# A change to a kernel

A Trainium2 kernel in raw Bass. Each change is traced through the code before it is run; then its result is given, and at the end why.

## The inputs

From the reference program:

~~~python
kernel_name = 'mk_macaron_d1_jaxref_r8_30e8dd'
_drawn_inputs = setup_inputs
def setup_inputs(seed: int=0):
    np.random.seed(seed)
    _w = jnp.asarray
    def _L0_attn_setup():
        import jax, jax.numpy as jnp
        import numpy as np
        B, T, D = (4, 256, 128)
        NUM_HEADS, HEAD_DIM = (16, 64)
        ROPE_THETA = 10000.0
        def precompute_freqs_cis(dim, max_seq_len, theta=10000.0):
            inv_freq = 1.0 / theta ** (jnp.arange(0, dim, 2, dtype=jnp.float32) / dim)
            freqs = jnp.outer(jnp.arange(max_seq_len, dtype=jnp.float32), inv_freq)
            return (jnp.cos(freqs), jnp.sin(freqs))
        def apply_rotary_emb(x, cos, sin):
            c = cos[None, None, :, :]
            s = sin[None, None, :, :]
            x1, x2 = jnp.split(x.astype(jnp.float32), 2, axis=-1)
            return jnp.concatenate([x1 * c - x2 * s, x1 * s + x2 * c], axis=-1).astype(x.dtype)
        key = jax.random.key(seed)
        ks = jax.random.split(key, 5)
        scale = 1.0 / np.sqrt(D)
        return {'x': jax.random.normal(ks[0], (B, T, D), dtype=jnp.float32), 'wq': jax.random.normal(ks[1], (NUM_HEADS * HEAD_DIM, D), dtype=jnp.float32) * scale, 'wk': jax.random.normal(ks[2], (NUM_HEADS * HEAD_DIM, D), dtype=jnp.float32) * scale, 'wv': jax.random.normal(ks[3], (NUM_HEADS * HEAD_DIM, D), dtype=jnp.float32) * scale, 'wo': jax.random.normal(ks[4], (D, NUM_HEADS * HEAD_DIM), dtype=jnp.float32) * scale}
    _L0_attn_in = _L0_attn_setup()
    def _L0_ffn_setup():
        import jax, jax.numpy as jnp
        import numpy as np
        DIM = 128
        HIDDEN = 384
        SCALE = 1.0 / 127.0
        def _dequant(w_int, dtype):
            return w_int.astype(dtype) * jnp.asarray(SCALE, dtype)
        key = jax.random.key(seed)
        k_x, k_g, k_u, k_d = jax.random.split(key, 4)
        x = jax.random.normal(k_x, (4, 256, DIM), dtype=jnp.float32)
        w_gate = jax.random.randint(k_g, (HIDDEN, DIM), -127, 128, dtype=jnp.int32)
        w_up = jax.random.randint(k_u, (HIDDEN, DIM), -127, 128, dtype=jnp.int32)
        w_down = jax.random.randint(k_d, (DIM, HIDDEN), -127, 128, dtype=jnp.int32)
        return {'x': x, 'w_gate': w_gate, 'w_up': w_up, 'w_down': w_down}
    _L0_ffn_in = _L0_ffn_setup()
    _d = {'L0_attn_x': _L0_attn_in['x'], 'L0_attn_wq': _L0_attn_in['wq'], 'L0_attn_wk': _L0_attn_in['wk'], 'L0_attn_wv': _L0_attn_in['wv'], 'L0_attn_wo': _L0_attn_in['wo'], 'L0_ffn_w_gate': _L0_ffn_in['w_gate'], 'L0_ffn_w_up': _L0_ffn_in['w_up'], 'L0_ffn_w_down': _L0_ffn_in['w_down']}
    _x0 = _d['L0_attn_x']
    _d['L0_attn_x'] = jax.random.normal(jax.random.fold_in(jax.random.key(seed), 1), (4, 1024, 128), dtype=_x0.dtype)
    del _x0
    return _d
def setup_inputs(seed=0):
    import zlib
    import numpy as np
    out = dict(_drawn_inputs(seed))
    spreads = {}
    factors = {'L0_attn_wq': 8.0, 'L0_attn_wk': 8.0, 'L0_attn_wv': 8.0, 'L0_attn_wo': 8.0}
    for name, (base, spread) in spreads.items():
        noise = np.random.default_rng([zlib.crc32(name.encode()), seed]).standard_normal(out[name].shape)
        drawn = base * np.exp(spread * noise) if base else spread * noise
        out[name] = jnp.asarray(drawn.astype(out[name].dtype))
    for name, factor in factors.items():
        out[name] = (out[name] * factor).astype(out[name].dtype)
    return out
~~~

## The kernel

This version passes the check below. Parts that the changes do not touch are left out, as marked.

~~~python
import concourse.bass as bass
from concourse import mybir
from contextlib import ExitStack
F32 = mybir.dt.float32
F32R = mybir.dt.float32r
BF16 = mybir.dt.bfloat16
INT32 = mybir.dt.int32
ACT = mybir.ActivationFunctionType
ALU = mybir.AluOpType
AX = mybir.AxisListType
BATCH, SEQ, DIM = 4, 1024, 128
HEADS, HEAD_DIM, HIDDEN = 16, 64, 384
TOKENS = BATCH * SEQ
ROPE_THETA = 10000.0
EPS = 1e-5
DEQUANT = 1.0 / 127.0
SCORE_SCALE = HEAD_DIM ** -0.5
P = 128
CHUNK = 512
N_CHUNKS = TOKENS // CHUNK
FF_TILES = HIDDEN // P
PAIRS = HEADS // 2
ALL_PAIRS = BATCH * PAIRS
BLOCKS = SEQ // P
HALF = HEAD_DIM // 2
MASKED = -1e30
EXP_AND_LN = "natural_log_exp_and_others"
def some(count):
    return not isinstance(count, int) or count > 0
def settle(engine):
    engine.nop(nofuse=True)
def for_each(engine, count, body):
    body(0)
    if count > 1:
        with engine.Fori(1, count) as i:
            body(i)
def macaron_half(nc, tag, x, x_arrived, x_rest_arrived, weights, mean_of, eps_col, mem_a, mem_b, banks, xn_out, x_out, stored, prefetch):
    (gate_high, gate_low), (up_high, up_low), w_down = weights
    with ExitStack() as ctx:
        def sem(name):
            return ctx.enter_context(nc.semaphore(f"{tag}_{name}"))
        def sb(name, shape, dt=F32):
            return ctx.enter_context(nc.sbuf_tensor(f"{tag}_{name}", shape, dt))
        silu, hidden = [mem_a[:, u, :] for u in (0, 1)], [mem_a[:, u, :] for u in (2, 3)]
        xn_b, centred_b = [mem_a[:, u, :] for u in (4, 5)], [mem_a[:, u, :] for u in (6, 7)]
        centred_a, square_a, square_b, xn_a = (mem_b[:, u, :] for u in range(4))
        rstd_a, rstd_b = sb("rstd_a", [P, CHUNK]), sb("rstd_b", [P, CHUNK])
        xn_high = [sb(f"xn_high{u}", [P, CHUNK], F32R) for u in range(2)]
        xn_low = [sb(f"xn_low{u}", [P, CHUNK], F32R) for u in range(2)]
        gate, up, down, mean, var_a, var_b = banks[0:2], banks[2:4], banks[4], banks[5], banks[6], banks[7]
        mean_a_full, centred_a_done, square_a_done = sem("mean_a_full"), sem("centred_a_done"), sem("square_a_done")
        var_a_full, ln_a_done, rstd_a_done, xn_a_done = sem("var_a_full"), sem("ln_a_done"), sem("rstd_a_done"), sem("xn_a_done")
        high_done, low_done = sem("high_done"), sem("low_done")
        mean_b_full, centred_b_done, square_b_done = sem("mean_b_full"), sem("centred_b_done"), sem("square_b_done")
        var_b_full, ln_b_done, rstd_b_done, xn_b_done = sem("var_b_full"), sem("ln_b_done"), sem("rstd_b_done"), sem("xn_b_done")
        gate_full, up_full, silu_done, hidden_done, down_done = (sem(n) for n in (
            "gate_full", "up_full", "silu_done", "hidden_done", "down_done"))
        x_done = sem("x_done")
        norm_b = xn_out is not None
        K = FF_TILES
        PAIRS_OF_CHUNKS = N_CHUNKS // 2
        def cols(c):
            return bass.ds(c * CHUNK, CHUNK)
        def all_chunks(engine, chunk):
            for u in range(2):
                chunk(0, u, True, False)
# ... lines 67 to 71 left out
        with nc.Block() as block:
            @block.tensor
            def _(pe):
                def mean_a(c):
                    if some(c):
                        pe.wait_ge(centred_a_done, c)
                    nc.tensor.matmul(mean[:], mean_of[:], x[:, cols(c)], start=True, stop=True).then_inc(mean_a_full, 1)
                def variance_a(c):
                    pe.wait_ge(square_a_done, c + 1)
                    if some(c):
                        pe.wait_ge(ln_a_done, c)
                    nc.tensor.matmul(var_a[:], mean_of[:], square_a, start=True, stop=True).then_inc(var_a_full, 1)
                def mean_b(c, a_done):
                    pe.wait_ge(x_done, c + 1)
                    pe.wait_ge(centred_a_done, a_done)
                    nc.tensor.matmul(mean[:], mean_of[:], x[:, cols(c)], start=True, stop=True).then_inc(mean_b_full, 1)
                def variance_b(c):
                    pe.wait_ge(square_b_done, c + 1)
                    if some(c):
                        pe.wait_ge(ln_b_done, c)
                    nc.tensor.matmul(var_b[:], mean_of[:], square_b, start=True, stop=True).then_inc(var_b_full, 1)
                def product(out, high, low, u, k):
                    w = slice(k * P, (k + 1) * P)
# ... lines 95 to 97 left out
                def chunk(i, u, first, last):
# ... lines 99 to 117 left out
                    if not last:
                        if first and u == 0 and x_rest_arrived is not None:
                            pe.wait_ge(x_rest_arrived, 16)
                        if norm_b and not first:
                            pe.wait_ge(centred_b_done, c - 1)
# ... lines 123 to 134 left out
                if x_arrived is not None:
                    pe.wait_ge(x_arrived, 16)
                for c in range(2):
                    mean_a(c)
# ... lines 139 to 145 left out
            def _(act):
# ... lines 147 to 163 left out
                def rstd_of_b(c):
# ... lines 165 to 168 left out
                    act.wait_ge(ln_b_done, c + 1)
                    nc.scalar.activation(rstd_b[:], rstd_b[:], ACT.Exp, scale=-0.5).then_inc(rstd_b_done, 1)
                def chunk(i, u, first, last):
                    c = 2 * i + u
# ... lines 173 to 202 left out
            def _(dve):
                def centre_a(c):
                    dve.wait_ge(mean_a_full, c + 1)
                    if some(c):
                        dve.wait_ge(xn_a_done, c)
                    nc.vector.tensor_tensor(centred_a, x[:, cols(c)], mean[:], ALU.subtract).then_inc(centred_a_done, 1)
                def normalise_a(c, u, first):
                    dve.wait_ge(rstd_a_done, c + 1)
                    if some(c):
                        dve.wait_ge(low_done, c)
                    nc.vector.tensor_tensor(xn_a, centred_a, rstd_a[:], ALU.mult).then_inc(xn_a_done, 1)
                    dve.wait_ge(xn_a_done, c + 1)
                    if not first:
                        dve.wait_ge(up_full, K * (c - 1))
                    nc.vector.tensor_copy(xn_high[u][:], xn_a).then_inc(high_done, 1)
                    dve.wait_ge(high_done, c + 1)
                    nc.vector.tensor_tensor(xn_low[u][:], xn_a, xn_high[u][:].bitcast(F32), ALU.subtract).then_inc(low_done, 1)
                def centre_b(c, u):
                    dve.wait_ge(mean_b_full, c + 1)
                    if some(c - 1):
                        dve.wait_ge(xn_b_done, c - 1)
                    nc.vector.tensor_tensor(centred_b[u], x[:, cols(c)], mean[:], ALU.subtract).then_inc(centred_b_done, 1)
                def chunk(i, u, first, last):
                    c = 2 * i + u
                    def hidden_of(k):
                        n, m = K * c + k, K * u + k
                        dve.wait_ge(silu_done, n + 1)
                        dve.wait_ge(up_full, n + 1)
                        if not (first and m < 2):
                            dve.wait_ge(down_done, n - 1)
                        nc.vector.tensor_tensor(hidden[m % 2], silu[m % 2], up[m % 2][:], ALU.mult).then_inc(hidden_done, 1)
                    hidden_of(0)
                    if not last:
                        centre_a(c + 2)
                    hidden_of(1)
                    hidden_of(2)
                    if norm_b and not (first and u == 0):
                        centre_b(c - 1, 1 - u)
                    dve.wait_ge(down_done, K * (c + 1))
                    nc.vector.scalar_tensor_tensor(out=x[:, cols(c)], in0=down[:], scalar=0.5, in1=x[:, cols(c)],
                                                   op0=ALU.mult, op1=ALU.add).then_inc(x_done, 1)
                    if not last:
                        normalise_a(c + 2, u, False)
                if x_arrived is not None:
                    dve.wait_ge(x_arrived, 16)
                for c in range(2):
                    centre_a(c)
                    normalise_a(c, c, True)
                all_chunks(dve, chunk)
                if norm_b:
                    dve.wait_ge(x_done, N_CHUNKS)
                    centre_b(N_CHUNKS - 1, 1)
            if norm_b:
                @block.gpsimd
                def _(pool):
                    def body(i):
                        for u in range(2):
                            c = 2 * i + u
                            if some(i):
                                pool.wait_ge(stored[u], 16 * i)
                            pool.wait_ge(rstd_b_done, c + 1)
                            nc.gpsimd.tensor_tensor(xn_b[u], centred_b[u], rstd_b[:], ALU.mult).then_inc(xn_b_done, 1)
                    for_each(pool, PAIRS_OF_CHUNKS, body)
            @block.sync
            def _(sp):
                def body(i):
                    for u in range(2):
                        c = 2 * i + u
                        if norm_b:
                            sp.wait_ge(xn_b_done, c + 1)
                            sp.dma_start(xn_out[:, cols(c)], xn_b[u]).then_inc(stored[u], 16)
                        else:
                            sp.wait_ge(x_done, c + 1)
                            sp.dma_start(x_out[:, cols(c)], x[:, cols(c)]).then_inc(stored[u], 16)
                body(0)
                if prefetch is not None:
                    xn_cur, w_cur, w_pairs, loaded = prefetch
                    for u in range(2):
                        sp.wait_ge(stored[u], 16)
                    sp.dma_start(xn_cur[:, 0, :], xn_out[:, 0:SEQ]).then_inc(loaded[0], 16)
                    sp.dma_start(w_cur[:, 0, :], w_pairs[0]).then_inc(loaded[0], 16)
                with sp.Fori(1, PAIRS_OF_CHUNKS) as i:
                    body(i)
                if x_out is not None:
                    for u in range(2):
                        sp.wait_ge(stored[u], 16 * PAIRS_OF_CHUNKS)
def attention(nc, x, xn_dram, xn_stored, w_pairs, wo_pairs, xn_cur, w_cur, loaded, cos, sin, tables_arrived, constants,
              probs_mem, v_stage, banks):
    ones64, tri_mask, ident, ident16, mask16 = constants
    ctx = ExitStack()
    with ctx:
        def sb(name, shape, dt=F32):
            return ctx.enter_context(nc.sbuf_tensor(name, shape, dt))
        def sem(name):
            return ctx.enter_context(nc.semaphore(name))
        wo_cur = sb("wo_cur", [P, 2, DIM])
# ... lines 299 to 319 left out
        max_bank, proj_bank, norm_bank = banks[4:6], banks[6], banks[7]
        ahead_banks = banks[0:4]
# ... lines 322 to 327 left out
        proj_full, proj_free = sem("proj_full"), sem("proj_free")
# ... lines 329 to 336 left out
        STEPS = [(0, j) for j in (0, 1, 3, 2)] + [(1, j) for j in (0, 1, 7, 2, 6, 3, 5, 4)]
        LAST = [3, 11]
        NS = len(STEPS)
        DIAG = [s for s, (c, j) in enumerate(STEPS) if j >= 4 * c]
        SUMS = [s for s, (c, j) in enumerate(STEPS) if (c, j) != (1, 0)]
        MAX_TILES = [(h, i, c) for h in range(2) for i in range(BLOCKS) for c in range(i // 4 + 1)]
        NT = len(MAX_TILES) + 1
        PER_STEP = 3
        LAG = 2
        SLOTS = 4
        N_FILL = 16 * 14
        def first_col(s):
            c, j = STEPS[s]
            return max(0, P * (j - 4 * c))
        def proj_unit(p2, u, n):
            return 12 * p2 + 8 * u + n + 1
        def v_unit(quad, n):
            return 12 * quad + 4 + n + 1
        def sums_through(p, s):
            return len(SUMS) * p + len([t for t in SUMS if t <= s])
        def sums_before(p, s, back):
            return sums_through(p, s - back) if s >= back else sums_through(p - 1, s - back + NS)
        PROJ_AT = {1: 0, 3: 1, 5: 2, 7: 3}
        ROPE_AT = {s + 1: n for s, n in PROJ_AT.items()}
        HIGH_AT = {s + 2: n for s, n in PROJ_AT.items()}
        SPLIT_AT = {s + 3: n for s, n in PROJ_AT.items()}
        V_AT = {(0, 9): 0, (0, 10): 1, (0, 11): 2, (1, 0): 3}
        block = ctx.enter_context(nc.Block())
        @block.tensor
        def _(pe):
            def project(p2, u, n, ahead=False):
                t, c = divmod(n, 2)
                if n == 0:
                    pe.wait_ge(loaded[u], 32 * (p2 + 1))
                freed = proj_unit(p2, u, 0 if ahead else n) - 1
                if some(freed):
                    pe.wait_ge(proj_free, freed)
                nc.tensor.matmul((ahead_banks[n] if ahead else proj_bank)[:], w_cur[:, u, t * P:(t + 1) * P], xn_cur[:, u, c * CHUNK:(c + 1) * CHUNK],
                                 start=True, stop=True).then_inc(proj_full, 1)
            def project_v(quad, n):
                if some(v_unit(quad, n) - 1):
                    pe.wait_ge(proj_free, v_unit(quad, n) - 1)
                for b in range(2):
                    last = nc.tensor.matmul(proj_bank[:, 256 * b:256 * (b + 1)],
                                            xn_cur[:, 0, (2 * n + b) * P:(2 * n + b + 1) * P], w_cur[:, 0, 256:512],
                                            start=True, stop=True)
                last.then_inc(proj_full, 1)
            def max_tile(p, u, k):
                h, i, c = MAX_TILES[k]
                w = CHUNK if c < i // 4 else P * (i % 4 + 1)
                if some(NT * p + k - 1 + (k == 0)):
                    pe.wait_ge(max_free, NT * p + k - 1 + (k == 0))
                rows = slice(HEAD_DIM * h, HEAD_DIM * (h + 1))
                nc.tensor.matmul(max_bank[k % 2][:, 0:w], high[u][0][rows, i * P:(i + 1) * P],
                                 high[u][1][rows, c * CHUNK:c * CHUNK + w], start=True, stop=True).then_inc(max_full, 1)
            def max_to_rows(p):
                pe.wait_ge(max_ready, p + 1)
                pe.wait_ge(max_free, NT * p + NT - 2)
                nc.tensor.matmul(max_bank[0][0:2 * BLOCKS, 0:P], max_all[:], ident[:], start=True, stop=True).then_inc(max_full, 1)
            def score(p, u, s, h):
                c, j = STEPS[s]
# ... lines 398 to 426 left out
            def project_out(p, i, u, c):
                if c == 0:
                    pe.wait_ge(wo_loaded[u], 16 * (i + 1))
                pe.wait_ge(head_done, 2 * p + c + 1)
                pe.wait_ge(norm_free, 4 * p + 2 * c + 1)
                nc.tensor.matmul(norm_bank[:], wo_cur[:, u, :], head_out[:, c, :], start=True, stop=True).then_inc(norm_full, 1)
            def pair(i, u, first, last):
                p = 2 * i + u
                has_prev, has_next, has_next2 = not (first and u == 0), not (last and u == 1), not last
                for s in range(NS):
                    if s == 0:
                        if first:
                            pe.wait_ge(ones_done, 4)
                        pe.wait_ge(filled[u], N_FILL * (i + 1))
                        pe.wait_ge(v_copied[u], 16 * (i + 1))
                    if s == 0 and has_next:
                        pe.wait_ge(split_done, 4 * (p + 2))
                    tiles = [k for k in range(PER_STEP * s, PER_STEP * (s + 1)) if has_next and k < NT - 1]
                    for h in range(2):
                        score(p, u, s, h)
                        if tiles:
                            max_tile(p + 1, 1 - u, tiles.pop(0))
                    if s >= LAG:
                        times_v(p, u, s - LAG)
                    elif has_prev:
                        times_v(p - 1, 1 - u, s - LAG + NS)
                    for k in tiles:
                        max_tile(p + 1, 1 - u, k)
                    if s in PROJ_AT and has_next2:
                        project(i + 1, u, PROJ_AT[s])
                    if s == 2 and has_prev:
                        sum_probs(p - 1, 1)
                    if s == 4 and has_prev:
                        project_out(p - 1, i - 1 + u, 1 - u, 1)
                    if s == 6:
                        sum_probs(p, 0)
                    if s == 8:
                        project_out(p, i, u, 0)
                    if (u, s) in V_AT and has_next2:
                        project_v(i + 1, V_AT[u, s])
                    if s == 8 and has_next:
                        max_to_rows(p + 1)
# ... lines 469 to 538 left out
            def pair(i, u, first, last):
                p = 2 * i + u
                has_prev, has_next2 = not (first and u == 0), not last
                for s in range(NS):
                    for h in range(2):
                        exponentials(p, s, h)
                    if s in HIGH_AT and has_next2:
                        round_high(i + 1, u, HIGH_AT[s])
                    if s in PROJ_AT and has_next2:
                        swap(i + 1, u, PROJ_AT[s])
                    if s == 2 and has_prev:
                        invert(p - 1, 1)
                    if s == 6:
                        invert(p, 0)
                    if (u, s) in V_AT and has_next2:
                        keep_v(i + 1, V_AT[u, s], 16 * (i + 1), 16 * (i + 1))
# ... lines 555 to 573 left out
        def _(dve):
# ... lines 575 to 606 left out
            def join_max(p):
                dve.wait_ge(max_free, NT * p + NT - 1)
                both = max_all[:].rearrange("p (h i) -> p h i", h=2)[:, :, 4:]
                left = max_left[:].rearrange("p (h i) -> p h i", h=2)[:, :, 4:]
                nc.vector.tensor_tensor(both, both, left, ALU.max).then_inc(max_ready, 1)
# ... lines 612 to 623 left out
            def add_to_x(p, batch, c):
                dve.wait_ge(norm_full, 4 * p + 2 * c + 2)
                cols = bass.ds(batch * SEQ + c * CHUNK, CHUNK)
                nc.vector.tensor_tensor(x[:, cols], norm_bank[:], x[:, cols], ALU.add).then_inc(norm_free, 1)
            def pair(i, u, first, last):
                p = 2 * i + u
                has_prev, has_next, has_next2 = not (first and u == 0), not (last and u == 1), not last
                for s in range(NS):
                    if has_next:
                        for k in range(PER_STEP * s, min(PER_STEP * (s + 1), NT - 1)):
                            max_of(p + 1, k)
                    if s == 8 and has_next:
                        join_max(p + 1)
                    if s == 9 and has_next:
                        negate_rows(p + 1, i + u, 1 - u)
                    if s == 3 and has_prev:
                        normalise(p - 1, 1)
                    if s == 7:
                        normalise(p, 0)
                    if s in SPLIT_AT and has_next2:
                        split(i + 1, u, SPLIT_AT[s])
                    if s in ROPE_AT and has_next2:
                        rope(i + 1, u, ROPE_AT[s])
                    if s == 5 and has_prev:
                        add_to_x(p - 1, (2 * i + u - 1) // PAIRS, 1)
                    if s == 9:
                        add_to_x(p, i // (PAIRS // 2), 0)
            def rotate_ahead(u):
# ... lines 652 to 655 left out
                split(0, u, 3, ahead=True)
            dve.wait_ge(tables_arrived, 32)
            rotate_ahead(0)
            for k in range(NT - 1):
# ... lines 660 to 672 left out
        @block.gpsimd
        def _(pool):
            def add_terms(p2, u, n, ahead=False):
                m, b = 4 * (2 * p2 + u) + n, ahead and n % 2
                pool.wait_ge(rope_done, m + 1)
                if some(m - ahead):
                    pool.wait_ge(split_done, m - ahead)
                nc.gpsimd.tensor_tensor(rotated_of[b][:], t_cos_of[b][:], t_sin_of[b][:], ALU.add).then_inc(add_done, 1)
            def add_probs(p, s):
                c, j = STEPS[s]
                x0 = first_col(s)
                if (c, j) == (1, 0):
                    return
                pool.wait_ge(probs_done, 2 * NS * p + 2 * s + 2)
                if j == 0 or (c, j) == (1, 1):
                    if some(4 * (p - 1) + 2 * c + 1):
                        pool.wait_ge(norm_full, 4 * (p - 1) + 2 * c + 1)
                else:
                    pool.wait_ge(sum_step, sums_through(p, s) - 1)
                if (c, j) == (0, 0):
                    settle(pool)
                for h in range(2):
                    new = probs[:, s % SLOTS, h, x0:]
                    acc = psum_p[c][h]
                    if (c, j) == (0, 0):
                        last = nc.gpsimd.tensor_copy(acc[:, 0:P], new[:, 0:P])
                    elif j == 1:
                        last = nc.gpsimd.tensor_tensor(acc[:, x0:], probs[:, (s - 1) % SLOTS, h, x0:], new, ALU.add)
                    else:
                        last = nc.gpsimd.tensor_tensor(acc[:, x0:], acc[:, x0:], new, ALU.add)
                last.then_inc(sum_step, 1)
            def pair(i, u, last):
                p = 2 * i + u
                for s in range(NS):
                    if s in ROPE_AT and not last:
                        add_terms(i + 1, u, ROPE_AT[s])
                    add_probs(p, s)
            for u in range(2):
                for h in range(2):
                    nc.gpsimd.memset(k_l1[u][h][HEAD_DIM:HEAD_DIM + 1, :].bitcast(F32), 1.0).then_inc(ones_done, 1)
            pool.wait_ge(ones_done, 4)
            for u in range(2):
                for n in range(4):
                    add_terms(0, u, n, ahead=True)
            for u in range(2):
                pair(0, u, False)
            with pool.Fori(1, ALL_PAIRS // 2 - 1) as i:
                for u in range(2):
                    pair(i, u, False)
            for u in range(2):
                pair(ALL_PAIRS // 2 - 1, u, True)
        @block.sync
        def _(sp):
            def load(p2, u, batch, w_index):
                sp.dma_start(xn_cur[:, u, :], xn_dram[:, bass.ds(batch * SEQ, SEQ)]).then_inc(loaded[u], 16)
                sp.dma_start(w_cur[:, u, :], w_pairs[w_index]).then_inc(loaded[u], 16)
            def load_wo(u, w_index):
                sp.dma_start(wo_cur[:, u, :], wo_pairs[w_index]).then_inc(wo_loaded[u], 16)
            def fill(p, u):
                (qh, kh), (ql, kl) = high[u], low[u]
                sp.wait_ge(split_done, 4 * p + 4)
                settle(sp)
                if some(2 * NS * (p - 1)):
                    sp.wait_ge(scores_full, 2 * NS * (p - 1))
                for h in range(2):
                    rows = slice(HEAD_DIM * h, HEAD_DIM * (h + 1))
                    for dst, src in ((k_hh[u][h][0:HEAD_DIM, :], kh), (k_hh[u][h][HEAD_DIM:P, :], kh),
                                     (q_hl[u][h][0:HEAD_DIM, :], qh), (q_hl[u][h][HEAD_DIM:P, :], ql),
                                     (k_l1[u][h][0:HEAD_DIM, :], kl), (q_hm[u][h][0:HEAD_DIM, :], qh)):
                        sp.dma_start(dst.bitcast(F32), src[rows, :].bitcast(F32)).then_inc(filled[u], 16)
            def copy_v(p, quad, u):
                sp.wait_ge(proj_free, v_unit(quad, 3))
                settle(sp)
                if some(NS * (p - 1)):
                    sp.wait_ge(out_step, NS * (p - 1))
                sp.dma_start(v_cur[:, u, :, :], v_stage[:, :, u * P:(u + 1) * P]).then_inc(v_copied[u], 16)
            def send_max(p, u):
                sp.wait_ge(max_free, NT * (p + 1))
                for h in range(2):
                    sp.dma_start(q_hm[u][h][HEAD_DIM:HEAD_DIM + 1, :].bitcast(F32),
                                 neg_max_rows[BLOCKS * h:BLOCKS * (h + 1), :].bitcast(F32)).then_inc(filled[u], 16)
            def pair(i, u, first, last):
                p = 2 * i + u
                if not (last and u == 1):
                    fill(p + 1, 1 - u)
                    copy_v(p + 1, i + u, 1 - u)
                    if not (last or (last is None and u == 1)):
                        sp.wait_ge(proj_full, proj_unit(i + 1, u, 0) - 1 if not u else v_unit(i + 1, 3))
                        load(i + 1 + u, 1 - u, (2 * i + u + 3) // PAIRS, (2 * i + u + 3) % PAIRS)
                    if not (first and u == 0):
                        sp.wait_ge(norm_full, 4 * (p - 1) + 4)
                    load_wo(1 - u, (2 * i + u + 1) % PAIRS)
                    send_max(p + 1, 1 - u)
            for u in range(2):
                sp.wait_ge(xn_stored[u], 16 * N_CHUNKS // 2)
            load(0, 1, 0, 1)
            load_wo(0, 0)
            fill(0, 0)
            copy_v(0, 0, 0)
            sp.wait_ge(proj_full, v_unit(0, 3))
            load(1, 0, 0, 2)
            send_max(0, 0)
            for u in range(2):
                pair(0, u, True, False)
            with sp.Fori(1, ALL_PAIRS // 2 - 2) as i:
                for u in range(2):
                    pair(i, u, False, False)
            for u in range(2):
                pair(ALL_PAIRS // 2 - 2, u, False, None)
            for u in range(2):
                pair(ALL_PAIRS // 2 - 1, u, False, True)
def macaron(nc, x_t, w_gate_t, w_up_t, w_down_t, w_pairs, wo_pairs, cos_d, sin_d, y_t):
    xn_dram = nc.dram_tensor("xn_scratch", [P, TOKENS], F32, kind="Internal").ap()
    ctx = ExitStack()
    with ctx:
        def sb(name, shape, dt=F32):
            return ctx.enter_context(nc.sbuf_tensor(name, shape, dt))
        x = sb("x", [P, TOKENS])
        shared_a = sb("shared_a", [P, TOKENS])
        shared_b = sb("shared_b", [P, BLOCKS * 256])
        cos, sin = sb("cos", [P, SEQ]), sb("sin", [P, SEQ])
        split_weights = [[sb(f"w_{n}_{part}", [P, HIDDEN], F32R) for part in ("high", "low")] for n in ("gate", "up")]
        w_down = sb("w_down", [P, FF_TILES, DIM])
        mean_of, eps_col = sb("mean_of", [P, P]), sb("eps_col", [P, 1])
        ones64, tri_mask, ident = sb("ones64", [P, HEAD_DIM]), sb("tri_mask", [P, CHUNK]), sb("ident", [P, P])
        ident16, mask16 = sb("ident16", [P, P], BF16), sb("mask16", [P, P], BF16)
        xn_cur = sb("xn_cur", [P, 2, SEQ])
        w_cur = sb("w_cur", [P, 2, 512])
        banks = [ctx.enter_context(nc.psum_tensor(f"bank{i}", [P, CHUNK], F32)) for i in range(8)]
        def sem(name):
            return ctx.enter_context(nc.semaphore(name))
        x_arrived, x_rest_arrived, tables_arrived = sem("x_arrived"), sem("x_rest_arrived"), sem("tables_arrived")
        loaded = [sem(f"loaded{u}") for u in range(2)]
        xn_stored, x_stored = ([sem(f"{n}_stored{u}") for u in range(2)] for n in ("xn", "x"))
        with ExitStack() as setup:
            w_int = [setup.enter_context(nc.sbuf_tensor(f"w_int{n}", [P, HIDDEN], INT32)) for n in range(3)]
            w_float = [setup.enter_context(nc.sbuf_tensor(f"w_float{n}", [P, HIDDEN], F32)) for n in range(2)]
            arrived = [setup.enter_context(nc.semaphore(f"w_arrived{n}")) for n in range(3)]
            constants = setup.enter_context(nc.semaphore("constants"))
            dequantised, high_done, low_done = (setup.enter_context(nc.semaphore(n)) for n in (
                "dequantised", "w_high_done", "w_low_done"))
            with nc.Block() as block:
                @block.sync
                def _(sp):
                    for n, w in enumerate((w_gate_t, w_up_t, w_down_t)):
                        sp.dma_start(w_int[n][:], w).then_inc(arrived[n], 16)
                        if n == 0:
                            sp.dma_start(x[:, 0:2 * CHUNK], x_t[:, 0:2 * CHUNK]).then_inc(x_arrived, 16)
                    sp.dma_start(x[:, 2 * CHUNK:], x_t[:, 2 * CHUNK:]).then_inc(x_rest_arrived, 16)
                    sp.dma_start(cos[:], cos_d).then_inc(tables_arrived, 16)
                    sp.dma_start(sin[:], sin_d).then_inc(tables_arrived, 16)
                @block.vector
                def _(dve):
                    nc.vector.memset(mean_of[:], 1.0 / DIM).then_inc(constants, 1)
                    nc.vector.memset(eps_col[:], EPS).then_inc(constants, 1)
                    nc.vector.memset(ones64[:], 1.0).then_inc(constants, 1)
                    nc.vector.memset(tri_mask[:], 0.0).then_inc(constants, 1)
                    nc.vector.memset(ident[:], 1.0).then_inc(constants, 1)
                    nc.vector.memset(ident16[:], 1.0).then_inc(constants, 1)
                    nc.vector.memset(mask16[:], 0.0).then_inc(constants, 1)
                    for n in range(2):
                        dve.wait_ge(arrived[n], 16)
                        nc.vector.tensor_scalar(w_float[n][:], w_int[n][:], DEQUANT, None, ALU.mult).then_inc(dequantised, 1)
                        dve.wait_ge(dequantised, n + 1)
                        high, low = split_weights[n]
                        nc.vector.tensor_copy(high[:], w_float[n][:]).then_inc(high_done, 1)
                        dve.wait_ge(high_done, n + 1)
                        nc.vector.tensor_tensor(low[:], w_float[n][:], high[:].bitcast(F32), ALU.subtract).then_inc(low_done, 1)
                    dve.wait_ge(arrived[2], 16)
                    nc.vector.tensor_scalar(w_down[:].rearrange("p k d -> p (k d)"), w_int[2][:], DEQUANT, None,
                                            ALU.mult).then_inc(dequantised, 1)
                    dve.wait_ge(low_done, 2)
                    dve.wait_ge(dequantised, 3)
                @block.gpsimd
                def _(pool):
                    pool.wait_ge(constants, 7)
                    for diagonal in (ident, ident16):
                        nc.gpsimd.affine_select(out=diagonal[:], in_=diagonal[:], compare_op=ALU.is_equal, fill=0.0, base=0,
                                                pattern=[[1, P]], channel_multiplier=-1).then_inc(constants, 1)
                    nc.gpsimd.affine_select(out=mask16[:], in_=mask16[:], compare_op=ALU.is_ge, fill=MASKED, base=0,
                                            pattern=[[1, P]], channel_multiplier=-1).then_inc(constants, 1)
                    tri = tri_mask[:, CHUNK - P:]
                    nc.gpsimd.affine_select(out=tri, in_=tri, compare_op=ALU.is_ge, fill=MASKED, base=0,
                                            pattern=[[-1, P]], channel_multiplier=1).then_inc(constants, 1)
                    pool.wait_ge(constants, 11)
        weights = (*split_weights, w_down)
        mem_a = shared_a[:].rearrange("p (t n) -> p t n", n=CHUNK)
        mem_b = shared_b[:].rearrange("p (t n) -> p t n", n=CHUNK)
        v_stage = shared_b[:].rearrange("p (b d) -> p b d", d=256)
        macaron_half(nc, "first", x, x_arrived, x_rest_arrived, weights, mean_of, eps_col, mem_a, mem_b, banks, xn_dram, None,
                     xn_stored, (xn_cur, w_cur, w_pairs, loaded))
        attention(nc, x, xn_dram, xn_stored, w_pairs, wo_pairs, xn_cur, w_cur, loaded, cos, sin, tables_arrived,
                  (ones64, tri_mask, ident, ident16, mask16), shared_a, v_stage, banks)
        macaron_half(nc, "second", x, None, None, weights, mean_of, eps_col, mem_a, mem_b, banks, None, y_t,
                     x_stored, None)
def kernel(L0_attn_x, L0_attn_wq, L0_attn_wk, L0_attn_wv, L0_attn_wo, L0_ffn_w_gate, L0_ffn_w_up, L0_ffn_w_down):
    import numpy as np
    import concourse.bacc as bacc
    from concourse.bass_utils import run_bass_kernel_spmd
    def per_pair(w, heads):
        return np.asarray(w).reshape(-1, heads * HEAD_DIM, DIM).transpose(0, 2, 1)
    wq, wk = per_pair(L0_attn_wq, 2), per_pair(L0_attn_wk, 2)
    wv = np.repeat(per_pair(L0_attn_wv, 4), 2, axis=0)
# ... lines 876 to 878 left out
    c, s = np.cos(angles).astype(np.float32), np.sin(angles).astype(np.float32)
    arrays = {
        "x_t": np.ascontiguousarray(np.asarray(L0_attn_x).reshape(TOKENS, DIM).T),
        "w_gate_t": np.ascontiguousarray(np.asarray(L0_ffn_w_gate).T),
        "w_up_t": np.ascontiguousarray(np.asarray(L0_ffn_w_up).T),
        "w_down_t": np.ascontiguousarray(w_down),
        "w_pairs": np.ascontiguousarray(np.concatenate([wq, wk, wv], axis=2)),
        "wo_pairs": np.ascontiguousarray(np.asarray(L0_attn_wo).T.reshape(PAIRS, P, DIM)),
        "cos_d": np.ascontiguousarray(np.concatenate([c, c, c, c])),
        "sin_d": np.ascontiguousarray(np.concatenate([-s, s, -s, s])),
    }
    nc = bacc.Bacc("TRN2", target_bir_lowering=False, num_devices=1)
    args = [nc.dram_tensor(n, a.shape, mybir.dt.from_np(a.dtype), kind="ExternalInput").ap() for n, a in arrays.items()]
    y_t = nc.dram_tensor("y_t", [P, TOKENS], F32, kind="ExternalOutput").ap()
# ... lines 893 to 896 left out
~~~

## The check

Each version is built for the chip and then run in the instruction-level simulator with its race detector on. The run must end, and the outputs must be finite and agree with the reference within bounds. A version can fail by a data race, a semaphore race, a deadlock, NaN or inf, wrong values, a read of memory that it has not written, or a refusal by the build. The simulator fills memory that was never written with NaN and refuses most reads of bytes that still belong to an earlier tile. The race detector takes semaphore waits and drains, with what follows from them, as order. Queue order serves between TensorE's matmuls and transposes, except in the row-tile case below; on another engine it does not order a compute instruction's write after an earlier compute instruction's read, whatever the distance. It also counts as data races, when nothing orders them, two engines on one PSUM bank and 32-partition quadrant, reads included; two matmuls from different row tiles of one tiling mode into one bank and quadrant; and two Pool instructions in which different Q7 cores both read or both write the same 16 partitions, the cores being counted from each operand's start partition. A wait on an engine's compute instruction covers its earlier compute instructions. Most reads of SBUF or PSUM bytes last written under another tensor's name are refused, padding included.

## Change 1, to the kernel above

~~~diff
--- before.py
+++ after.py
@@ -1,5 +1,6 @@
 import concourse.bass as bass
 from concourse import mybir
+from collections import namedtuple
 from contextlib import ExitStack
 F32 = mybir.dt.float32
 F32R = mybir.dt.float32r
@@ -25,6 +26,7 @@
 HALF = HEAD_DIM // 2
 MASKED = -1e30
 EXP_AND_LN = "natural_log_exp_and_others"
+Ahead = namedtuple("Ahead", "w_plain w_arrived w_out w_qk w_v xn_cur qk_loaded v_loaded xn_loaded")
 def some(count):
     return not isinstance(count, int) or count > 0
 def settle(engine):
@@ -34,7 +36,7 @@
     if count > 1:
         with engine.Fori(1, count) as i:
             body(i)
-def macaron_half(nc, tag, x, x_arrived, x_rest_arrived, weights, mean_of, eps_col, mem_a, mem_b, banks, xn_out, x_out, stored, prefetch):
+def macaron_half(nc, tag, x, x_arrived, x_rest_arrived, weights, mean_of, eps_col, mem_a, mem_b, banks, xn_out, x_out, stored, ahead):
     (gate_high, gate_low), (up_high, up_low), w_down = weights
     with ExitStack() as ctx:
         def sem(name):
@@ -42,7 +44,7 @@
         def sb(name, shape, dt=F32):
             return ctx.enter_context(nc.sbuf_tensor(f"{tag}_{name}", shape, dt))
         silu, hidden = [mem_a[:, u, :] for u in (0, 1)], [mem_a[:, u, :] for u in (2, 3)]
-        xn_b, centred_b = [mem_a[:, u, :] for u in (4, 5)], [mem_a[:, u, :] for u in (6, 7)]
+        xn_b_parts = [mem_a[:, u:u + 2, :].bitcast(F32R) for u in (4, 6)]
         centred_a, square_a, square_b, xn_a = (mem_b[:, u, :] for u in range(4))
         rstd_a, rstd_b = sb("rstd_a", [P, CHUNK]), sb("rstd_b", [P, CHUNK])
         xn_high = [sb(f"xn_high{u}", [P, CHUNK], F32R) for u in range(2)]
@@ -57,6 +59,11 @@
             "gate_full", "up_full", "silu_done", "hidden_done", "down_done"))
         x_done = sem("x_done")
         norm_b = xn_out is not None
+        if norm_b:
+            xn_b, centred_b = ([sb(f"{n}{u}", [P, CHUNK])[:] for u in range(2)] for n in ("xn_b", "centred_b"))
+            w_parts = sb("w_parts", [P, PAIRS, 2, 512], F32R)
+            w_high_done, w_low_done, w_stored = sem("w_high_done"), sem("w_low_done"), sem("w_stored")
+            xn_b_high_done, xn_b_low_done = sem("xn_b_high_done"), sem("xn_b_low_done")
         K = FF_TILES
         PAIRS_OF_CHUNKS = N_CHUNKS // 2
         def cols(c):
@@ -258,10 +265,23 @@
                     def body(i):
                         for u in range(2):
                             c = 2 * i + u
+                            pool.wait_ge(rstd_b_done, c + 1)
+                            nc.gpsimd.tensor_tensor(xn_b[u], centred_b[u], rstd_b[:], ALU.mult).then_inc(xn_b_done, 1)
+                            pool.wait_ge(xn_b_done, c + 1)
                             if some(i):
                                 pool.wait_ge(stored[u], 16 * i)
-                            pool.wait_ge(rstd_b_done, c + 1)
-                            nc.gpsimd.tensor_tensor(xn_b[u], centred_b[u], rstd_b[:], ALU.mult).then_inc(xn_b_done, 1)
+                            settle(pool)
+                            nc.gpsimd.tensor_copy(xn_b_parts[u][:, 0, :], xn_b[u]).then_inc(xn_b_high_done, 1)
+                            pool.wait_ge(xn_b_high_done, c + 1)
+                            nc.gpsimd.tensor_tensor(xn_b_parts[u][:, 1, :], xn_b[u], xn_b_parts[u][:, 0, :].bitcast(F32),
+                                                    ALU.subtract).then_inc(xn_b_low_done, 1)
+                    pool.wait_ge(ahead.w_arrived, 16 * (PAIRS // 2))
+                    for n in range(PAIRS // 2):
+                        pairs = slice(2 * n, 2 * n + 2)
+                        nc.gpsimd.tensor_copy(w_parts[:, pairs, 0, :], ahead.w_plain[:, pairs, :]).then_inc(w_high_done, 1)
+                        pool.wait_ge(w_high_done, n + 1)
+                        nc.gpsimd.tensor_tensor(w_parts[:, pairs, 1, :], ahead.w_plain[:, pairs, :],
+                                                w_parts[:, pairs, 0, :].bitcast(F32), ALU.subtract).then_inc(w_low_done, 1)
                     for_each(pool, PAIRS_OF_CHUNKS, body)
             @block.sync
             def _(sp):
@@ -269,26 +289,34 @@
                     for u in range(2):
                         c = 2 * i + u
                         if norm_b:
-                            sp.wait_ge(xn_b_done, c + 1)
-                            sp.dma_start(xn_out[:, cols(c)], xn_b[u]).then_inc(stored[u], 16)
+                            sp.wait_ge(xn_b_low_done, c + 1)
+                            sp.dma_start(xn_out[:, :, cols(c)], xn_b_parts[u][:].bitcast(F32)).then_inc(stored[u], 16)
                         else:
                             sp.wait_ge(x_done, c + 1)
                             sp.dma_start(x_out[:, cols(c)], x[:, cols(c)]).then_inc(stored[u], 16)
+                if norm_b:
+                    for n in range(PAIRS // 2):
+                        sp.wait_ge(w_low_done, n + 1)
+                        for pair in (2 * n, 2 * n + 1):
+                            sp.dma_start(ahead.w_out[pair], w_parts[:, pair, :, :].bitcast(F32)).then_inc(w_stored, 16)
                 body(0)
-                if prefetch is not None:
-                    xn_cur, w_cur, w_pairs, loaded = prefetch
+                if norm_b:
+                    sp.wait_ge(w_stored, 16 * PAIRS)
                     for u in range(2):
                         sp.wait_ge(stored[u], 16)
-                    sp.dma_start(xn_cur[:, 0, :], xn_out[:, 0:SEQ]).then_inc(loaded[0], 16)
-                    sp.dma_start(w_cur[:, 0, :], w_pairs[0]).then_inc(loaded[0], 16)
+                    sp.dma_start(ahead.w_qk[:].bitcast(F32), ahead.w_out[0][:, :, 0:256]).then_inc(ahead.qk_loaded, 16)
+                    sp.dma_start(ahead.w_v[:].bitcast(F32), ahead.w_out[0][:, :, 256:512]).then_inc(ahead.v_loaded, 16)
+                    sp.dma_start(ahead.xn_cur[:].bitcast(F32), xn_out[:, :, 0:SEQ]).then_inc(ahead.xn_loaded, 16)
                 with sp.Fori(1, PAIRS_OF_CHUNKS) as i:
                     body(i)
                 if x_out is not None:
                     for u in range(2):
                         sp.wait_ge(stored[u], 16 * PAIRS_OF_CHUNKS)
-def attention(nc, x, xn_dram, xn_stored, w_pairs, wo_pairs, xn_cur, w_cur, loaded, cos, sin, tables_arrived, constants,
+def attention(nc, x, xn_dram, xn_stored, wo_pairs, ahead_of, cos, sin, tables_arrived, constants,
               probs_mem, v_stage, banks):
     ones64, tri_mask, ident, ident16, mask16 = constants
+    w_split, w_qk, w_v, xn_cur = ahead_of.w_out, ahead_of.w_qk, ahead_of.w_v, ahead_of.xn_cur
+    qk_loaded, v_loaded, xn_loaded = ahead_of.qk_loaded, ahead_of.v_loaded, ahead_of.xn_loaded
     ctx = ExitStack()
     with ctx:
         def sb(name, shape, dt=F32):
@@ -367,19 +395,27 @@
             def project(p2, u, n, ahead=False):
                 t, c = divmod(n, 2)
                 if n == 0:
-                    pe.wait_ge(loaded[u], 32 * (p2 + 1))
+                    pe.wait_ge(qk_loaded, 16 * (2 * p2 + u + 1))
+                    if u == 0:
+                        pe.wait_ge(xn_loaded, 16 * (p2 + 1))
                 freed = proj_unit(p2, u, 0 if ahead else n) - 1
                 if some(freed):
                     pe.wait_ge(proj_free, freed)
-                nc.tensor.matmul((ahead_banks[n] if ahead else proj_bank)[:], w_cur[:, u, t * P:(t + 1) * P], xn_cur[:, u, c * CHUNK:(c + 1) * CHUNK],
-                                 start=True, stop=True).then_inc(proj_full, 1)
+                out = (ahead_banks[n] if ahead else proj_bank)[:]
+                w, xs = slice(t * P, (t + 1) * P), slice(c * CHUNK, (c + 1) * CHUNK)
+                nc.tensor.matmul(out, w_qk[:, 0, w], xn_cur[:, 0, xs], start=True, stop=False)
+                nc.tensor.matmul(out, w_qk[:, 0, w], xn_cur[:, 1, xs], start=False, stop=False)
+                nc.tensor.matmul(out, w_qk[:, 1, w], xn_cur[:, 0, xs], start=False, stop=True).then_inc(proj_full, 1)
             def project_v(quad, n):
+                if n == 0:
+                    pe.wait_ge(v_loaded, 16 * (quad + 1))
                 if some(v_unit(quad, n) - 1):
                     pe.wait_ge(proj_free, v_unit(quad, n) - 1)
                 for b in range(2):
-                    last = nc.tensor.matmul(proj_bank[:, 256 * b:256 * (b + 1)],
-                                            xn_cur[:, 0, (2 * n + b) * P:(2 * n + b + 1) * P], w_cur[:, 0, 256:512],
-                                            start=True, stop=True)
+                    out, keys = proj_bank[:, 256 * b:256 * (b + 1)], slice((2 * n + b) * P, (2 * n + b + 1) * P)
+                    nc.tensor.matmul(out, xn_cur[:, 0, keys], w_v[:, 0, :], start=True, stop=False)
+                    nc.tensor.matmul(out, xn_cur[:, 0, keys], w_v[:, 1, :], start=False, stop=False)
+                    last = nc.tensor.matmul(out, xn_cur[:, 1, keys], w_v[:, 0, :], start=False, stop=True)
                 last.then_inc(proj_full, 1)
             def max_tile(p, u, k):
                 h, i, c = MAX_TILES[k]
@@ -723,9 +759,11 @@
                 pair(ALL_PAIRS // 2 - 1, u, True)
         @block.sync
         def _(sp):
-            def load(p2, u, batch, w_index):
-                sp.dma_start(xn_cur[:, u, :], xn_dram[:, bass.ds(batch * SEQ, SEQ)]).then_inc(loaded[u], 16)
-                sp.dma_start(w_cur[:, u, :], w_pairs[w_index]).then_inc(loaded[u], 16)
+            def load_qk(w_index):
+                sp.dma_start(w_qk[:].bitcast(F32), w_split[w_index][:, :, 0:256]).then_inc(qk_loaded, 16)
+            def load_v_and_xn(w_index, batch):
+                sp.dma_start(w_v[:].bitcast(F32), w_split[w_index][:, :, 256:512]).then_inc(v_loaded, 16)
+                sp.dma_start(xn_cur[:].bitcast(F32), xn_dram[:, :, bass.ds(batch * SEQ, SEQ)]).then_inc(xn_loaded, 16)
             def load_wo(u, w_index):
                 sp.dma_start(wo_cur[:, u, :], wo_pairs[w_index]).then_inc(wo_loaded[u], 16)
             def fill(p, u):
@@ -756,22 +794,26 @@
                 if not (last and u == 1):
                     fill(p + 1, 1 - u)
                     copy_v(p + 1, i + u, 1 - u)
-                    if not (last or (last is None and u == 1)):
-                        sp.wait_ge(proj_full, proj_unit(i + 1, u, 0) - 1 if not u else v_unit(i + 1, 3))
-                        load(i + 1 + u, 1 - u, (2 * i + u + 3) // PAIRS, (2 * i + u + 3) % PAIRS)
                     if not (first and u == 0):
                         sp.wait_ge(norm_full, 4 * (p - 1) + 4)
                     load_wo(1 - u, (2 * i + u + 1) % PAIRS)
+                    if not (last or (last is None and u == 1)):
+                        sp.wait_ge(proj_full, proj_unit(i + 1, u, 3))
+                        load_qk((2 * i + u + 3) % PAIRS)
                     send_max(p + 1, 1 - u)
-            for u in range(2):
-                sp.wait_ge(xn_stored[u], 16 * N_CHUNKS // 2)
-            load(0, 1, 0, 1)
+                    if u == 1 and not (last or last is None):
+                        load_v_and_xn((2 * i + 4) % PAIRS, (2 * i + 4) // PAIRS)
             load_wo(0, 0)
+            sp.wait_ge(proj_full, proj_unit(0, 0, 3))
+            load_qk(1)
             fill(0, 0)
             copy_v(0, 0, 0)
-            sp.wait_ge(proj_full, v_unit(0, 3))
-            load(1, 0, 0, 2)
             send_max(0, 0)
+            for u in range(2):
+                sp.wait_ge(xn_stored[u], 16 * N_CHUNKS // 2)
+            sp.wait_ge(proj_full, proj_unit(0, 1, 3))
+            load_qk(2)
+            load_v_and_xn(2, 0)
             for u in range(2):
                 pair(0, u, True, False)
             with sp.Fori(1, ALL_PAIRS // 2 - 2) as i:
@@ -781,8 +823,9 @@
                 pair(ALL_PAIRS // 2 - 2, u, False, None)
             for u in range(2):
                 pair(ALL_PAIRS // 2 - 1, u, False, True)
-def macaron(nc, x_t, w_gate_t, w_up_t, w_down_t, w_pairs, wo_pairs, cos_d, sin_d, y_t):
-    xn_dram = nc.dram_tensor("xn_scratch", [P, TOKENS], F32, kind="Internal").ap()
+def macaron(nc, x_t, w_gate_t, w_up_t, w_down_t, w_qkv, wo_pairs, cos_d, sin_d, y_t):
+    xn_dram = nc.dram_tensor("xn_scratch", [P, 2, TOKENS], F32, kind="Internal").ap()
+    w_split = nc.dram_tensor("w_scratch", [PAIRS, P, 2, 512], F32, kind="Internal").ap()
     ctx = ExitStack()
     with ctx:
         def sb(name, shape, dt=F32):
@@ -796,13 +839,17 @@
         mean_of, eps_col = sb("mean_of", [P, P]), sb("eps_col", [P, 1])
         ones64, tri_mask, ident = sb("ones64", [P, HEAD_DIM]), sb("tri_mask", [P, CHUNK]), sb("ident", [P, P])
         ident16, mask16 = sb("ident16", [P, P], BF16), sb("mask16", [P, P], BF16)
-        xn_cur = sb("xn_cur", [P, 2, SEQ])
-        w_cur = sb("w_cur", [P, 2, 512])
+        xn_cur = sb("xn_cur", [P, 2, SEQ], F32R)
+        w_qk = sb("w_qk", [P, 2, 256], F32R)
+        w_v = sb("w_v", [P, 2, 256], F32R)
         banks = [ctx.enter_context(nc.psum_tensor(f"bank{i}", [P, CHUNK], F32)) for i in range(8)]
         def sem(name):
             return ctx.enter_context(nc.semaphore(name))
         x_arrived, x_rest_arrived, tables_arrived = sem("x_arrived"), sem("x_rest_arrived"), sem("tables_arrived")
-        loaded = [sem(f"loaded{u}") for u in range(2)]
+        w_arrived, qk_loaded, v_loaded, xn_loaded = (sem(n) for n in ("w_arrived", "qk_loaded", "v_loaded", "xn_loaded"))
+        first_half = ctx.enter_context(ExitStack())
+        w_plain = first_half.enter_context(nc.sbuf_tensor("w_plain", [P, PAIRS, 512], F32))
+        ahead = Ahead(w_plain, w_arrived, w_split, w_qk, w_v, xn_cur, qk_loaded, v_loaded, xn_loaded)
         xn_stored, x_stored = ([sem(f"{n}_stored{u}") for u in range(2)] for n in ("xn", "x"))
         with ExitStack() as setup:
             w_int = [setup.enter_context(nc.sbuf_tensor(f"w_int{n}", [P, HIDDEN], INT32)) for n in range(3)]
@@ -819,6 +866,9 @@
                         if n == 0:
                             sp.dma_start(x[:, 0:2 * CHUNK], x_t[:, 0:2 * CHUNK]).then_inc(x_arrived, 16)
                     sp.dma_start(x[:, 2 * CHUNK:], x_t[:, 2 * CHUNK:]).then_inc(x_rest_arrived, 16)
+                    for n in range(PAIRS // 2):
+                        pairs = slice(2 * n, 2 * n + 2)
+                        sp.dma_start(w_plain[:, pairs, :], w_qkv[:, pairs, :]).then_inc(w_arrived, 16)
                     sp.dma_start(cos[:], cos_d).then_inc(tables_arrived, 16)
                     sp.dma_start(sin[:], sin_d).then_inc(tables_arrived, 16)
                 @block.vector
@@ -860,8 +910,9 @@
         mem_b = shared_b[:].rearrange("p (t n) -> p t n", n=CHUNK)
         v_stage = shared_b[:].rearrange("p (b d) -> p b d", d=256)
         macaron_half(nc, "first", x, x_arrived, x_rest_arrived, weights, mean_of, eps_col, mem_a, mem_b, banks, xn_dram, None,
-                     xn_stored, (xn_cur, w_cur, w_pairs, loaded))
-        attention(nc, x, xn_dram, xn_stored, w_pairs, wo_pairs, xn_cur, w_cur, loaded, cos, sin, tables_arrived,
+                     xn_stored, ahead)
+        first_half.close()
+        attention(nc, x, xn_dram, xn_stored, wo_pairs, ahead, cos, sin, tables_arrived,
                   (ones64, tri_mask, ident, ident16, mask16), shared_a, v_stage, banks)
         macaron_half(nc, "second", x, None, None, weights, mean_of, eps_col, mem_a, mem_b, banks, None, y_t,
                      x_stored, None)
@@ -882,7 +933,7 @@
         "w_gate_t": np.ascontiguousarray(np.asarray(L0_ffn_w_gate).T),
         "w_up_t": np.ascontiguousarray(np.asarray(L0_ffn_w_up).T),
         "w_down_t": np.ascontiguousarray(w_down),
-        "w_pairs": np.ascontiguousarray(np.concatenate([wq, wk, wv], axis=2)),
+        "w_qkv": np.ascontiguousarray(np.concatenate([wq, wk, wv], axis=2).transpose(1, 0, 2)),
         "wo_pairs": np.ascontiguousarray(np.asarray(L0_attn_wo).T.reshape(PAIRS, P, DIM)),
         "cos_d": np.ascontiguousarray(np.concatenate([c, c, c, c])),
         "sin_d": np.ascontiguousarray(np.concatenate([-s, s, -s, s])),
~~~

### Trace

1. The hunks in order.
- `Ahead` tuple: names only.
- `xn_b_parts`: F32R views of mem_a tiles 4,5 and 6,7. `xn_b` and `centred_b` become their own tensors. `w_parts` and five semaphores are new.
- Pool: splits the eight weight pairs, then per chunk computes xn_b and its high and low parts.
- First-half SP: stores w_parts, stores xn parts to a [P,2,TOKENS] scratch, prefetches w_qk, w_v, xn_cur.
- PE `project` and `project_v`: three F32R matmuls for each output; waits on qk_loaded, v_loaded, xn_loaded.
- Attention SP: `load` becomes `load_qk` and `load_v_and_xn`; the `xn_stored` waits move after `send_max(0, 0)`.
- `macaron`: new DRAM scratch, w_plain freed by `first_half.close()`, w_qkv in [P, PAIRS, 512] layout.

2. Space during the first half, in KiB per partition: x 16, shared_a 16, shared_b 8, tables 8, split weights 6, w_down 1.5, small constants about 3.8, xn_cur 8, w_qk and w_v 4, w_plain 16, the half's chunk buffers 4+8+8, w_parts 32. That is about 139, far below 208. In attention, xn_cur plus w_qk plus w_v is 12, exactly what xn_cur plus w_cur was. Closed.

3. Weight split. Four DMAs raise w_arrived to 64 and Pool waits `16 * (PAIRS // 2)` = 64, the full total, so no partial count can serve. High n is awaited by `w_high_done, n + 1` before the subtraction. SP waits `w_low_done, n + 1`, which also covers the copy. Eight stores bring w_stored to 128, and `sp.wait_ge(w_stored, 16 * PAIRS)` precedes the reads of `w_out[0]` and the end of w_parts' life. Shapes agree: [P,2,512] on both sides of each store. Closed.

4. Can Pool overwrite xn_b[u] while the low subtraction of chunk c-2 still reads it? The write of chunk c comes before the stored wait. Chunk c-1, however, executes `pool.wait_ge(xn_b_done, c)` on a Pool compute instruction issued after that subtraction, and such a wait covers earlier compute instructions of that engine. Closed. The parts buffer is rewritten only after `stored[u] >= 16 * i`; at i = 1, 2, 3 these are 16, 32, 48, each reached by earlier stores only, since the next store needs the new low_done.

5. centred_b[u]: `centre_b(c)` waits `xn_b_done, c - 1`, the multiplication that read chunk c-2. Closed. The split instructions are one- or two-input Pool operations on SBUF from partition 0, so each core keeps its own partitions.

6. Projection matmuls. Each group goes start=True, False, False into one output, with the increment on the last matmul of the call. In project_v, the b = 0 group ends before b = 1 clears the bank's bits, so nothing accumulated is lost; the Trainium skill's PSUM page forbids two groups open there at once that both use `first_mm`. Columns are 512 or 256, within a bank. Legal.

7. Load counts. The prefetch gives qk_loaded 16 and xn_loaded 16. `load_qk(1)` follows proj_full 4 and gives 32. `proj_unit(0, 1, 3)` = 12, above v_unit(0,3) = 8, so w_qk, w_v and xn_cur are free before `load_qk(2)` and `load_v_and_xn(2, 0)`, giving 48, 32, 32. Project(1, 0) wants 48 and 32: met. Pair(i, 0) waits 12(i+1)+4 and loads pair 2i+3; pair(i, 1) waits 12(i+1)+12, loads pair 2i+4 and the next quad. At i = 5 the counts are 16*14 after u = 0, which is what project(6, 1) needs. At i = 13, u = 1 loads quad 15. At i = 14, u = 0 loads pair 31 and u = 1 loads none. No missing load.

8. Cycle? In pair p, SP needs project unit n = 3, issued at s = 7 of the same pair, using a load made one pair earlier. send_max needs the maxima through s = 8. The load of xn for pair(i+1, 0), needed at its s = 1, follows the send_max issued in pair(i, 1). No printed wait points back.

9. The moved waits. Besides xn_dram, what did `sp.wait_ge(xn_stored[u], 64)` protect? Within the first half the last wait on stored is Pool's 48 at i = 3 (and SP's 16 after body(0)); the end of the half waits stored only `if x_out is not None`, and x_out is None here. So the stores of chunks 6 and 7, which read xn_b_parts[0] and [1], i.e. shared_a elements 2048..4095, can be in flight when attention starts.

10. Who next writes those bytes? shared_a is passed as probs_mem. `probs[:, s % SLOTS, h, x0:]` with 4 slots, 2 heads and 512 columns makes 4096 fp32 elements, the size of shared_a. If the layout follows that index order, slots 2 and 3 sit on tiles 4..7 and are first written at s = 2 and 3 of pair 0; exponentials and the probs view are left out. Under any layout filling the buffer, some of these bytes are written during the first steps.

11. Which chain precedes that write? PE starts pair 0 after `filled[0] >= 224`: 12 increments from fill(0,0) and 2 from send_max(0,0), plus v_copied. Before the change these DMAs followed the xn_stored waits. Now the order is load_wo, load_qk(1), fill, copy_v, send_max, and only then xn_stored. PE also waits split_done 8, which needs qk_loaded 32 and the batch 0 prefetch. No printed wait on stored at 64 lies on this path.

12. Might the SP queue close it? The fill DMAs are issued after the chunk stores. The Trainium skill's DMA page says a later descriptor's completion does guarantee an earlier one's reading on the same engine and queue, so silicon may rarely or never show damage. The same page says completion is not FIFO per issuing engine, and the check counts semaphore waits and drains as order. A Block end was not relied on for DMA completion: the second half waits for its own stores explicitly. The suspicion stands.

13. DRAM side of the move: xn_dram batch 0 beyond the prefetch and all later batches are read after xn_stored 64; the prefetch reads only chunks 0 and 1 after both stored at 16. w_split is complete before any load. Those close.

14. Weighing: splits, load counts and PSUM groups hold. The one open place is the ACT write of probs over shared_a against the DMA reads by the last two xn stores, with no semaphore between them. The forecast is a data race; the remaining doubt lies in the unprinted lines and in how the check treats one DMA queue.

Verdict before the run: it fails with a data race (chance of passing: 27 in 100).

### Result

The version passed the check.

## Why change 1 passed

A near version failed with a semaphore race:

~~~text
SemaphoreRace: Pool (I-874) waits for semaphore $103 w_arrived >= 16, which can be met by SP (I-57) (incremented it to 16) and also by SP (I-60) (incremented it to 64): on hardware the wait may pass after either.
~~~

From that version to this one:

~~~diff
--- before.py
+++ after.py
@@ -276,7 +276,7 @@
                             nc.gpsimd.tensor_tensor(xn_b_parts[u][:, 1, :], xn_b[u], xn_b_parts[u][:, 0, :].bitcast(F32),
                                                     ALU.subtract).then_inc(xn_b_low_done, 1)
+                    pool.wait_ge(ahead.w_arrived, 16 * (PAIRS // 2))
                     for n in range(PAIRS // 2):
                         pairs = slice(2 * n, 2 * n + 2)
-                        pool.wait_ge(ahead.w_arrived, 16 * (n + 1))
                         nc.gpsimd.tensor_copy(w_parts[:, pairs, 0, :], ahead.w_plain[:, pairs, :]).then_inc(w_high_done, 1)
                         pool.wait_ge(w_high_done, n + 1)
~~~

The weight split could most easily have broken on `w_arrived`. SP sends `w_plain` with four DMAs, each `.then_inc(w_arrived, 16)`, for a total of 64. Pool waits once, `pool.wait_ge(ahead.w_arrived, 16 * (PAIRS // 2))`, which is that full total. Every one of the sixteen increments of every load is then needed before the first `tensor_copy` reads `w_plain`.

The near version had `pool.wait_ge(ahead.w_arrived, 16 * (n + 1))` inside the loop. Its message names the first of these waits, `w_arrived >= 16`, which "can be met by SP (I-57)" and "also by SP (I-60)", the increment that reached 64. Nothing ties the value 16 to the first load.

The deciding rule is in the message, and the Trainium skill's page "DMA: Bandwidth & Descriptors" agrees: DMAs in flight that share one semaphore can fill each other's counts, so an intermediate value does not tell which bytes landed. On a chip the near version could have split weights that had not arrived (not run).

After that wait, `w_high_done`, `w_low_done` and `w_stored` order the split, the stores and the reload of `w_out[0]`.

The trace in hindsight. Step 3 closed the real risk correctly. Step 12 went wrong. It quoted the rule that a later descriptor's completion means an earlier one has finished reading on the same engine and queue, then set it aside with "The suspicion stands". It assumed, without checking, that this order counts for nothing in the check.

The hazard was a write after a DMA read, exactly what that rule covers. The last xn stores and `fill(0, 0)` are all issued by SP. The stores span 128 partitions and the fills 64, so by the skill's divisor rule each uses all 16 engines. PE waits `filled[u], N_FILL * (i + 1)` before pair 0's scores, hence before their probs. That chain likely orders the stores' reads before the overwrite; the run shows only that no race was reported. Step 12's "silicon may rarely or never show damage" was therefore too weak a reading. The passing version does not have the race of step 14. The load counts in step 7 recount correctly.

To carry over. When several DMAs in flight share one semaphore, check that the consumer waits for their full total, or that each increment it does not count is ordered after the wait or after the increments it counts. When a completion wait is moved past a buffer's reuse, check whether the old DMA only reads the buffer and whether a later DMA on the same queue and engines is awaited first.
